# A change to a kernel

A Trainium2 kernel in raw Bass. Each change is traced through the code before it is run; then its result is given, and at the end why.

## The inputs

From the reference program:

~~~python
kernel_name = 'mk_decoder_postln_d4_seqx_r8_a9c818'
~~~

The reference program's inputs, by name, type and shape:

~~~text
x: float32 [16, 64, 128]
ctx_1024: float32 [16, 64, 128]
mask_BxSx1_ff1: float32 [16, 64, 1]
mask_BxS2_bk0: bool [16, 64]
mask_SxS2_bk1: bool [64, 64]
mask_Bx1xSxS2_ik1: int32 [16, 1, 64, 64]
L0_attn_Wq_w: float32 [128, 128]
L0_attn_Wq_b: float32 [128]
L0_attn_Wk_w: float32 [128, 128]
L0_attn_Wk_b: float32 [128]
L0_attn_Wv_w: float32 [128, 128]
L0_attn_Wv_b: float32 [128]
L0_attn_Wo_w: float32 [128, 128]
L0_attn_Wo_b: float32 [128]
L0_attn_Ww_w: float32 [16, 128]
L0_attn_Ww_b: float32 [16]
L0_attn_Wr_w: float32 [16, 128]
L0_attn_Wr_b: float32 [16]
L0_xattn_WQ: float32 [128, 128]
L0_xattn_bQ: float32 [128]
L0_xattn_WK: float32 [128, 128]
L0_xattn_bK: float32 [128]
L0_xattn_WV: float32 [128, 128]
L0_xattn_bV: float32 [128]
L0_xattn_WO: float32 [128, 128]
L0_xattn_bO: float32 [128]
L0_ffn_wqkv: float32 [2, 128, 1536]
L0_ffn_q_scale: float32 [2, 64]
L0_ffn_k_scale: float32 [2, 64]
L0_ffn_wo: float32 [2, 512, 128]
L0_ffn_ln_g: float32 [2, 128]
L0_ffn_ln_b: float32 [2, 128]
L0_ffn_w1: float32 [2, 128, 682]
L0_ffn_b1: float32 [2, 682]
L0_ffn_w2: float32 [2, 341, 128]
L0_ffn_b2: float32 [2, 128]
L1_attn_W_qkv: float32 [384, 128]
L1_xattn_Wq: float32 [128, 128]
L1_xattn_bq: float32 [128]
L1_xattn_Wk: float32 [128, 128]
L1_xattn_bk: float32 [128]
L1_xattn_Wv: float32 [128, 128]
L1_xattn_bv: float32 [128]
L1_xattn_Wo: float32 [128, 128]
L1_xattn_bo: float32 [128]
L1_ffn_scores: float32 [512, 8]
L1_ffn_expert_weights: float32 [512, 2]
L1_ffn_top_experts: int32 [512, 2]
L1_ffn_w1: float32 [128, 1024]
L1_ffn_w2: float32 [1024, 128]
L2_attn_W_in: float32 [128, 128]
L2_attn_b_in: float32 [128]
L2_attn_W_out: float32 [128, 128]
L2_attn_b_out: float32 [128]
L2_attn_decay: float32 []
L2_attn_mix: float32 []
L2_xattn_Wqkv: float32 [128, 384]
L2_xattn_bqkv: float32 [384]
L2_xattn_Wo: float32 [128, 128]
L2_xattn_bo: float32 [128]
L2_ffn_w_router: float32 [16, 128]
L2_ffn_gate_up_proj: float32 [16, 128, 512]
L2_ffn_down_proj: float32 [16, 256, 128]
L2_ffn_w_gate: float32 [256, 128]
L2_ffn_w_up: float32 [256, 128]
L2_ffn_w_down: float32 [128, 256]
L3_attn_W_q: float32 [128, 128]
L3_attn_W_k: float32 [128, 128]
L3_attn_W_v: float32 [128, 128]
L3_attn_W_o: float32 [128, 128]
L3_attn_b_o: float32 [128]
L3_attn_rel_emb: float32 [511, 8]
L3_xattn_Wq: float32 [128, 128]
L3_xattn_Wk: float32 [128, 128]
L3_xattn_Wv: float32 [128, 128]
L3_xattn_Wo: float32 [128, 128]
L3_ffn_Wg: float32 [8, 128]
L3_ffn_W1: float32 [8, 128, 512]
L3_ffn_b1: float32 [8, 512]
L3_ffn_W2: float32 [8, 512, 128]
L3_ffn_b2: float32 [8, 128]
~~~

## The kernel

This version passes the check below. Parts that the changes do not touch are left out, as marked.

~~~python
from contextlib import ExitStack
import numpy as np
import concourse.bass as bass
from concourse import mybir
ALU = mybir.AluOpType
ACT = mybir.ActivationFunctionType
F32 = mybir.dt.float32
I32 = mybir.dt.int32
U8 = mybir.dt.uint8
BF16 = mybir.dt.bfloat16
AX = mybir.AxisListType
P = 128
B, S = 16, 64
TOK = B * S
HALF = TOK // 2
NB = HALF // S
NT = HALF // P
MT = 2 * NT
# ... lines 19 to 23 left out
NE2, NF2 = 16, 256
NE3, NF3 = 8, 512
# ... lines 26 to 50 left out
class Tally:
    def __init__(self):
        self.count = {}
    def __call__(self, sem, n=1):
        self.count[id(sem)] = self.count.get(id(sem), 0) + n
        return self.count[id(sem)]
    def now(self, sem):
        return self.count.get(id(sem), 0)
# ... lines 59 to 157 left out
CHAIN_HALVES = ("dve.sc", "pool.ce", "act.ex", "pe.tu", "act.pt")
# ... lines 159 to 194 left out
def chain_jobs(stages):
    jobs, x_from = {}, -1
    for k, name in enumerate(stages):
# ... lines 198 to 204 left out
        for t in range(MT):
            for s_ in range(2 if name == "x2" else 1):
                for step, h, needs in chain_rows(name, t, s_):
# ... lines 208 to 210 left out
                    for n in needs:
                        own = h if step in CHAIN_HALVES else 1
# ... lines 213 to 218 left out
def chain_plan(stages):
# ... lines 220 to 248 left out
    for _ in jobs:
# ... lines 250 to 283 left out
        out[engine].append((what, name, (2 if name == "x2" else 1) * key[2] + key[3], key[2], key[3], key[4]))
    return out, max(end.values())
MIX0 = ["project", "scale", "state", "mix"]
STATE_BANK = ((4, 5), (3, 7))
BLOCKS = (TOK + NE2 * (P - 1)) // P
BATCHES = [(0, 4), (4, 16), (16, BLOCKS)]
# ... lines 290 to 296 stand in the diff
            gup, down, e3w1, e3w2, out):
    at, width = columns(FIRST + REST)
    eat, ewidth = columns(EARLY)
    n_first = sum(n for _, n in FIRST)
    RAWS, VS_WIDE, VS_NARROW = 3, 6, 4
    slots_x = nc.dram_tensor("slots_x", (BLOCKS * P, P + 1), F32, kind="Internal").ap()
# ... lines 303 to 309 stand in the diff
            return ctx.enter_context(nc.sbuf_tensor(name, shape, dt))
        def sem(name):
# ... lines 312 to 315 left out
        pairs = sb("pairs", [P, 4, HALF])
        X = sb("X", [P, MT, P])
        X1 = sb("X1", [P, MT, P])
        XB_id = sb("XB_id", [P, MT, P + 1])
# ... lines 320 to 331 left out
        ON = sb("ON", [P, 4, 2, P])
# ... lines 333 to 341 left out
        mixed = sb("mixed", [P, 3, P])
# ... lines 343 to 358 left out
        YF = sb("YF", [P, TOK])
# ... lines 360 to 365 left out
        zero = sb("zero", [P, P])
        ones = sb("ones", [P, P])
        tri = sb("tri", [P, P])
        newrow = sb("newrow", [P, NE2, MT])
        steps24 = sb("steps24", [P, BLOCKS + 1])
        full8 = sb("full8", [P, MT])
        slot = sb("slot", [P, MT], I32)
        owner = sb("owner", [P, BLOCKS + 1], I32)
        whose = sb("whose", [P, BLOCKS + 1])
        token_of = sb("token_of", [P, BLOCKS])
        upward = sb("upward", [P, 1])
        blk = sb("blk", [P, 3, NE3])
# ... lines 378 to 384 stand in the diff
        def w(name, a=0, b=None):
            o, n = at[name]
            return W[:, o + a:o + (n if b is None else b)]
# ... lines 388 to 399 left out
        lg, one, two, tmp, sig, gate = (
# ... lines 401 to 404 left out
        before = PM[:, :, :, :].rearrange("p a b q -> p (a b q)")[:, 0:(BLOCKS + 1) * NE2].rearrange("p (j e) -> p j e", e=NE2)
# ... lines 406 to 435 left out
        e2_w = room(0, NE2 * WIDE2, "p (e n) -> p e n", e=NE2)
        e3_w = room(0, NE3 * WIDE3, "p (e n) -> p e n", e=NE3)
        staged_w = [cap[:, 0].rearrange("p b k -> p (b k)"), cap[:, 1].rearrange("p b k -> p (b k)"),
# ... lines 439 to 444 stand in the diff
        H3 = [pairs[:, 1 + i, :] for i in range(3)]
        total_y = YF[:, :].rearrange("p (t n) -> p t n", t=MT)
        back_rows = [X1, HT[:, :, :].rearrange("p (t b) k -> p t (b k)", t=MT)]
        bank = [ctx.enter_context(nc.psum_tensor(f"bank{i}", [P, 512], F32)) for i in range(8)]
        first_in, rest_in, masks_in, f0_in, f1_in, g_in, e2_in, e3_in, wo_in = (sem(n) for n in (
            "first_in", "rest_in", "masks_in", "f0_in", "f1_in", "g_in", "e2_in", "e3_in", "wo_in"))
# ... lines 451 to 454 left out
        pool_init, init_dve, mixed_ready, mixed_full, quad_ready, masked = (sem(n) for n in (
# ... lines 456 to 488 left out
        score_ready, choice_ready, silu_ready, xe_ready, first_staged, xs_ready = (sem(n) for n in (
            "score_ready", "choice_ready", "silu_ready", "xe_ready", "first_staged", "xs_ready"))
        lg_ready, one_ready, slot_ready, mid_ready, block_ready = (sem(n) for n in (
            "lg_ready", "one_ready", "slot_ready", "mid_ready", "block_ready"))
        scattered, y_stored, gathered, token_in = (sem(n) for n in ("scattered", "y_stored", "gathered", "token_in"))
        xg_in = [sem(f"xg_in{i}") for i in range(2)]
        xg3_in = [(xg_in[0], 16), (xg_in[1], 16 * (len(BATCHES) - 1)), (f0_in, 16), (f1_in, 16), (g_in, 16), (token_in, 16)]
        b2_full, h3_full, staged = (sem(n) for n in ("b2_full", "h3_full", "staged"))
        h3_ready = sem("h3_ready")
        acc_ready, row_added = (sem(n) for n in ("acc_ready", "row_added"))
# ... lines 499 to 523 left out
        def bc(ap, shape, dim):
            return ap.unsqueeze(dim).to_broadcast(shape)
# ... lines 526 to 533 left out
        def _(sp):
# ... lines 535 to 543 left out
            sp.dma_start(X[:, :, :], xtok).then_inc(masks_in, 16)
            sp.dma_start(CT[:, :], ctxT).then_inc(masks_in, 16)
            sp.dma_start(ew2[:, :, :], exw[:, 0:NT, :]).then_inc(masks_in, 16)
            def output_weights(name):
                d, o = P // att[name]["heads"], at[f"{name}.o"][0]
                for c in range(2):
                    own = small[:, o:o + P].rearrange("(h c d) n -> c h d n", c=2, d=d)[c]
                    for b in range(2):
                        sp.dma_start(WO[b * S:(b + 1) * S, att[name]["i"] % 4, b, c, :], own).then_inc(wo_in, 16)
# ... lines 553 to 556 left out
            sp.wait_ge(ot_stored, 8)
            sp.dma_start(big[:, 0:a1], early[:, 0:a1]).then_inc(f0_in, 16)
            sp.dma_start(big[:, a1:a2], early[:, a1:a2]).then_inc(f1_in, 16)
# ... lines 560 to 569 stand in the diff
            for e in range(0, NE2, 4):
                sp.dma_start(e2_w[:, e:e + 4, 0:2 * NF2], gup[e:e + 4].rearrange("e p n -> p e n")).then_inc(e2_in, 16)
                for c in range(2):
# ... lines 573 to 584 left out
            for hh in range(2):
                sp.dma_start(X1[:, NT * hh:NT * hh + NT, :],
                             back_y[HALF * hh:HALF * (hh + 1), :].rearrange("(t p) n -> p t n", p=P)).then_inc(gathered, 16)
            for name in ATT[4:]:
                output_weights(name)
            for t in range(MT):
# ... lines 591 to 594 left out
                for b in (2 * t, 2 * t + 1):
# ... lines 596 to 598 left out
                    for c in range(2):
                        skew = bass.AP(tensor=scratch, offset=b * P * 512 + c * S * 512 + S - 1,
# ... lines 601 to 603 left out
            for e in range(0, NE3, 4):
                sp.dma_start(e3_w[:, e:e + 4, 0:NF3], e3w1[e:e + 4].rearrange("e p n -> p e n")).then_inc(e3_in, 16)
                for c in range(4):
# ... lines 607 to 621 stand in the diff
                if t % 2:
                    sp.wait_ge(restored, 2 * MT + t // 2 + 1)
                else:
                    sp.wait_ge(x_ready, LAST_NORM - MT + t // 2 + 1)
                sp.dma_start(out[:, t:t + 1, :], X[:, t:t + 1, :]).then_inc(out_sent, 16)
            sp.wait_ge(out_sent, 16 * MT)
        @block.tensor
        def _(pe):
# ... lines 630 to 637 left out
            ident = w("ident")
            pe.wait_ge(first_in, 32)
            for step, g in lagged(MIX0, 8):
# ... lines 641 to 644 left out
                if step == "state":
                    pe.wait_ge(vw_ready, due(vw_ready))
                    pe.transpose(fill(2, qT_ready)[:, 0:P], QK[:, j, 0:P], ident).then_inc(qT_full, 1)
                    pe.wait_ge(vj_ready, due(vj_ready))
                    for h in range(2):
                        r = slice(h * S, (h + 1) * S)
                        ps = fill(STATE_BANK[j][h], am_ready)
                        for d in (h, 1 - h):
                            own = slice(d * S, (d + 1) * S)
# ... lines 654 to 656 left out
                if step == "mix":
# ... lines 658 to 660 left out
                    for c in range(8):
                        for d in range(2):
                            own = slice(d * S, (d + 1) * S)
# ... lines 664 to 672 left out
            def x_to_features(src, t, b, used_by, said):
                pe.transpose(fill(b, used_by)[:, 0:P], src[:, t, :], ident).then_inc(said, 1)
            f1_at = {}
            def chain(part):
                at_ = {("x", t): f1_at[t] for t in f1_at if part == 1}
                for step, name, u, t, s_, h in planned[part]["pe"]:
# ... lines 679 to 691 left out
                    if step == "y" and not a:
# ... lines 693 to 708 left out
                        else:
                            pe.transpose(ps[:, 0:P], tile(YF, t), ident).then_inc(y_full, 1)
# ... lines 711 to 766 left out
                    if step == "fo":
                        pe.wait_ge(on_ready, at_["on", t])
                        pe.transpose(fill(BK["fo"], o_ready)[:, 0:P], OB[:, t % 4, :], ident).then_inc(folded, 1)
# ... lines 770 to 794 left out
            def early_logits(x_at):
                pe.wait_ge(xt_ready, x_at)
                ps = fill(0, lg_ready)
                for t in range(EARLY3):
                    last = mm(ps[:, t * NE3:(t + 1) * NE3], tile(XT, t), w("e3.r"), start=True, stop=True)
                last.then_inc(logit_full, 1)
            def early_ranks():
# ... lines 802 to 815 stand in the diff
                    pe.wait_ge(g_in, 16)
                    pe.wait_ge(xt_ready, x_at)
                mm(fill(BK[f"up{c % 2}"], chunk_ready)[:, :], early_w("g.w1", c * P, (c + 1) * P), half(XT, 0),
# ... lines 819 to 825 left out
            def first_ffn():
                for step, l, t, n in local["pe"]:
# ... lines 828 to 890 left out
                    if step == "hn":
                        pe.wait_ge(hn_ready, n + 1)
                        pe.transpose(fill(b_[0], h2_ready)[:, 0:P], res[:, t % 4, :], ident).then_inc(normed, 1)
# ... lines 894 to 908 left out
                    if step == "ag":
                        pe.wait_ge(yf_ready, n + 1)
                        pe.transpose(fill(b_[0], again_used)[:, 0:P], tile(YF, t), ident).then_inc(again_full, 1)
# ... lines 912 to 914 left out
                    if step == "fy":
                        pe.wait_ge(yf_ready, n + 1)
                        pe.transpose(fill(b_[0], y_used)[:, 0:P], tile(YF, t), ident).then_inc(y_full, 1)
# ... lines 918 to 929 left out
            def top1_ffn():
# ... lines 931 to 935 left out
                def take(j):
                    pe.wait_ge(xg_in[0 if j < BATCHES[0][1] else 1], 16 if j < BATCHES[0][1] else 16 * (len(BATCHES) - 1))
                    pe.transpose(fill(j % 2, xe_ready)[:, 0:P], XG[j], ident).then_inc(xe_full, 1)
# ... lines 939 to 952 left out
                pe.wait_ge(one_ready, 1)
# ... lines 954 to 957 left out
                mm(ps[:, 1, :, :], ones[:, :], chosen, start=True, stop=True).then_inc(rank_full, 1)
# ... lines 959 to 966 left out
            def top2_ffn():
                logits("e3.r", NE3, range(MT - 1, MT))
                pe.wait_ge(one_ready, 4)
                ps = fill(7, slot_ready)
                own = slice(2 * EARLY3, 2 * MT)
                incl = two[:, :, :].rearrange("p a b -> p (a b)").rearrange("p (e m) -> p e m", e=NE3)
                ranks = ps[:, 0:(MT - EARLY3) * NE2].rearrange("p (e m) -> p e m", e=NE3)
# ... lines 974 to 977 left out
                mm(fill(5, slot_ready)[:, 0:NE3], ones[:, :], incl[:, :, 2 * MT - 1], start=True, stop=True).then_inc(rank_full, 1)
                pe.wait_ge(one_ready, 5)
# ... lines 980 to 984 left out
                for hh in range(2):
# ... lines 986 to 989 left out
                    last.then_inc(b2_full, 1)
                def take(j):
                    group = [j >= a for a in XG_GROUPS[1:]].count(True)
                    pe.wait_ge(xg3_in[group][0], xg3_in[group][1] + 16 * (XG_GROUPS[group + 1] - XG_GROUPS[group]))
                    pe.transpose(fill(j % 2, xe_ready)[:, 0:P], XG3[j][:, 0:P], ident).then_inc(xe_full, 1)
# ... lines 995 to 1013 left out
            pe.wait_ge(init_dve, 1)
# ... lines 1015 to 1020 left out
        def _(act):
# ... lines 1022 to 1048 left out
            def chain(part):
                for step, name, u, t, s_, h in planned[part]["act"]:
# ... lines 1051 to 1090 left out
                    if step == "x":
# ... lines 1092 to 1096 left out
                        if name == "x3":
                            act.copy(XB[:, t, :], X[:, t, :]).then_inc(xs_ready, 1)
                            act.copy(XK[t // EARLY3][:, t % EARLY3, 0:P], X[:, t, :]).then_inc(xs_ready, 1)
                    if step == "ex" and name == "x3" and t == MT - 1 and h == 1:
                        act.wait_ge(logit_full, 2)
                        act.copy(lg[:, 0:EARLY3, 0:NE3], bank[0][:, 0:EARLY3 * NE3].rearrange("p (t e) -> p t e", t=EARLY3)).then_inc(lg_ready, 1)
# ... lines 1103 to 1187 left out
            def top1_ffn():
# ... lines 1189 to 1192 left out
                def fetch(j):
                    if j >= 4:
                        act.wait_ge(block_full, j - 3)
                    act.copy(first_w[j % 4], big[:, bass.ds(start[j], WIDE2)]).then_inc(first_staged, 1)
# ... lines 1197 to 1202 left out
                act.activation(sig[:, :, :], lg[:, :, :], ACT.Sigmoid).then_inc(score_ready, 1)
                act.wait_ge(one_ready, 2)
                for t in range(MT):
                    act.activation(XB[:, t, :], X[:, t, :], ACT.Copy, scale=col[:, 2, t:t + 1]).then_inc(xs_ready, 1)
                gates(0)
                act.wait_ge(slot_ready, 2)
# ... lines 1209 to 1218 left out
            def top2_ffn():
# ... lines 1220 to 1242 left out
                for hh in range(2):
# ... lines 1244 to 1247 left out
                    for t in (NT * hh + 1, NT * hh + 3):
                        act.wait_ge(rstd_ready, 13 * MT + hh + 1)
                        act.activation(X[:, t, :], total_y[:, t, :], ACT.Identity, bias=veps[:, t, :], scale=rstd[:, t, :]).then_inc(restored, 1)
# ... lines 1251 to 1259 left out
        def _(dve):
            due = Tally()
            def link(ins):
                ins.then_inc(dve_link, 1)
                dve.wait_ge(dve_link, due(dve_link))
            tt, ts, stt = dve.tensor_tensor, dve.tensor_scalar, dve.scalar_tensor_tensor
# ... lines 1266 to 1281 left out
                dve.tensor_copy(next_token[:, 1:P], w("ident", 0, P - 1))
                link(dve.memset(next_token[:, 0:1], 0.0))
                link(dve.memset(next_token[:, S:S + 1], 0.0))
            def fading():
# ... lines 1286 to 1288 left out
                ts(omix[:, :], w("mix"), -1.0, 1.0, ALU.mult, ALU.add).then_inc(init_dve, 1)
            def mask_x0():
# ... lines 1291 to 1295 left out
                ts(c0, c0, BIG, None, ALU.add).then_inc(masked, 1)
            def mask_x2():
# ... lines 1298 to 1300 left out
                ts(c1, c1, -1e9 / att["x2"]["scale"], None, ALU.add).then_inc(masked, 1)
            def mask_x3():
                link(ts(cap3, m_ik[:, :, :], 0.0, BIG, ALU.not_equal, ALU.mult))
                ts(cap3, cap3, -1e9 / att["x3"]["scale"], None, ALU.add).then_inc(masked, 1)
            def rank_tables():
                link(dve.memset(ones[:, :], 1.0))
                link(dve.tensor_tensor_scan(tri[:, :], ones[:, :], w("ident"), 0.0, ALU.mult, ALU.add))
                link(dve.tensor_tensor_scan(steps24[:, :], ones[:, 0:BLOCKS + 1], ones[:, 0:BLOCKS + 1], 0.0, ALU.mult, ALU.add))
                link(ts(full8[:, :], w("down8"), -float(P), float(P * MT), ALU.mult, ALU.add))
                link(dve.tensor_reduce(upward[:, :], tri[:, :], AX.X, ALU.add))
                link(ts(upward[:, :], upward[:, :], -1.0, float(P), ALU.mult, ALU.add))
                link(ts(token_of[:, :], steps24[:, 0:BLOCKS], float(P), upward[:, :], ALU.mult, ALU.add))
# ... lines 1313 to 1322 stand in the diff
                dve.wait_ge(mixed_full, 1)
                dve.tensor_copy(x2b[:, :], bank[2][:, 0:2]).then_inc(quad_ready, 1)
# ... lines 1325 to 1334 left out
            for step, g in lagged(MIX0, 8):
                j = g % 2
                if step == "project":
# ... lines 1338 to 1345 left out
                    ts(SS[:, j, :], SS[:, j, :], 1e-24, None, ALU.max).then_inc(ss0_ready, 1)
                if step == "scale":
# ... lines 1348 to 1357 left out
                    tt(VW[:, j, :].rearrange("p (h d) -> p h d", d=8),
                       Z[:, j, 256:384].rearrange("p (h d) -> p h d", d=8),
                       bc(SG[:, j, 0:16], [P, 16, 8], 2), ALU.mult).then_inc(vw_ready, 1)
                if step == "state":
                    if g >= 2:
                        dve.wait_ge(mix_full, g - 1)
                    for h in range(2):
                        dve.wait_ge(state_full, 2 * g + h + 1)
                        tt(AM[:, j, 4 * h:4 * h + 4, :], bank[STATE_BANK[j][h]][:, 0:4 * S].rearrange("p (s n) -> p s n", s=4),
                           bc(w("blocks", 0, S), [P, 4, S], 1), ALU.mult).then_inc(am_ready, 1)
                    if g in between:
                        between[g]()
            dve.wait_ge(init_dve, 1)
# ... lines 1371 to 1375 left out
            def finish(src, t, first=0):
                i = first + t % 4
                ts(X[:, t, :], src, mv[:, i, 0:1], rstd[:, i, :], ALU.subtract, ALU.mult).then_inc(x_ready, 1)
                norm_at[i] = due(x_ready)
            def own_norm_done(t, first=0):
                if first + t % 4 in norm_at:
                    dve.wait_ge(x_ready, norm_at[first + t % 4])
            def chain(part):
                used = {}
                xt_at = {}
                for step, name, u, t, s_, h in planned[part]["dve"]:
# ... lines 1387 to 1406 left out
                    if step == "sc":
# ... lines 1408 to 1411 left out
                        for b in (h,):
# ... lines 1413 to 1418 left out
                            if a["mask"] is None:
                                link(dve.tensor_reduce(top, sc, AX.X, ALU.max))
                                tt(dst, sc, bc(top, [P, 8, S], 2), ALU.subtract).then_inc(centered, 1)
# ... lines 1422 to 1435 left out
                            dve.tensor_reduce(top, dst, AX.X, ALU.max).then_inc(mx_ready, 1)
# ... lines 1437 to 1446 left out
                    if step == "re":
# ... lines 1448 to 1461 left out
                        elif name == "gelu":
                            dve.wait_ge(ew_ready, 1)
                            stt(out_, bank[BK["y"]][:, 0:P], ew[:, t:t + 1], X[:, t, :], ALU.mult, ALU.add).then_inc(y_used, 1)
# ... lines 1465 to 1481 left out
                        if step == "re" and t == MT - 1:
                            early_slots()
# ... lines 1484 to 1495 stand in the diff
                by_e = lambda v: v.rearrange("p (e t k) -> p e t k", e=NE3, k=2)
                dve.wait_ge(rank_full, 2)
                link(tt(by_e(place), by_e(bank[0][:, 0:n]), hot[:, early, :, :].rearrange("p t k e -> p e t k"), ALU.mult))
                link(dve.tensor_reduce(slotf[:, 0:2 * EARLY3], place.rearrange("p (e m) -> p m e", e=NE3), AX.X, ALU.add))
                dve.tensor_copy(slot3[:, 0:2 * EARLY3], slotf[:, 0:2 * EARLY3]).then_inc(slot_ready, 1)
            def first_ffn():
# ... lines 1502 to 1511 left out
                for step, l, t, n in local["dve"]:
# ... lines 1513 to 1517 left out
                    if step == "r1":
# ... lines 1519 to 1521 left out
                        ts(ss[:, t, :], ss[:, t, :], 1e-24, None, ALU.max).then_inc(ss_ready, 1)
# ... lines 1523 to 1532 left out
                    if step == "zq":
# ... lines 1534 to 1536 left out
                        tt(zr, zr, bc(rn[:, t, 0:8], [P, 8, S], 2), ALU.mult).then_inc(zr_ready, 1)
                    if step == "min":
# ... lines 1539 to 1541 left out
                        tt(sm[:, t % 2, :].rearrange("p (h k) -> p h k", h=8),
                           bank[LOCAL_BANK["sc"][0]][:, :].rearrange("p (h k) -> p h k", h=8),
                           bc(w("causal"), [P, 8, S], 1), ALU.min).then_inc(f_capped, 1)
# ... lines 1545 to 1586 left out
            def choose_first(dst, src, n, table, own=slice(0, MT), top=0):
                size = [P, own.stop - own.start, n]
                at, best, seen = tmp[:, own, 0:n], col[:, top, own], col[:, 1, own]
                link(dve.tensor_reduce(best, src, AX.X, ALU.max))
                link(tt(at, src, bc(best, size, 2), ALU.is_equal))
                link(tt(at, at, bc(table, size, 1), ALU.mult))
                link(dve.tensor_reduce(seen, at, AX.X, ALU.max))
                return tt(dst, at, bc(seen, size, 2), ALU.is_equal)
            def top1_ffn():
                dve.wait_ge(logit_full, 1)
                dve.tensor_copy(lg[:, :, :], bank[6][:, 0:MT * NE2].rearrange("p (t e) -> p t e", t=MT)).then_inc(lg_ready, 1)
                dve.wait_ge(lg_ready, 1)
                choose_first(one[:, :, :], lg[:, :, :], NE2, w("down16")).then_inc(one_ready, 1)
                dve.wait_ge(one_ready, 1)
                dve.wait_ge(score_ready, 1)
                link(tt(gate[:, :, :], one[:, :, :], sig[:, :, :], ALU.mult))
                dve.tensor_reduce(col[:, 2, :], gate[:, :, :], AX.X, ALU.add).then_inc(one_ready, 1)
                dve.wait_ge(rank_full, 1)
                upto, count = bank[7][:, 0:P], bank[7][:, P:2 * P]
                flat = lambda v: v.rearrange("p a b -> p (a b)")
# ... lines 1607 to 1619 left out
                ts(slot[:, :], col[:, 3, :], -1.0, None, ALU.add).then_inc(slot_ready, 1)
# ... lines 1621 to 1623 left out
                ts(owner[:, :], whose[:, :], float(NE2 - 1), float(WIDE2), ALU.min, ALU.mult).then_inc(slot_ready, 1)
# ... lines 1625 to 1638 left out
                def result(j):
                    dve.wait_ge(block_full, j + 1)
                    dve.tensor_copy(YB[j], bank[6 + j % 2][:, 0:P]).then_inc(block_ready, 1)
                for i in range(BLOCKS + 4):
                    for lag, work in ((4, result), (2, hidden), (0, copied)):
                        if 0 <= i - lag < BLOCKS:
                            work(i - lag)
# ... lines 1646 to 1654 stand in the diff
                link(choose_first(one8, l8, NE3, w("down8"), late, 2))
                link(stt(l8, one8, -BIG, l8, ALU.mult, ALU.add))
                link(choose_first(two8, l8, NE3, w("down8"), late))
                dve.wait_ge(one_ready, 3)
                flat = lambda v: v.rearrange("p a b -> p (a b)")
                dve.tensor_tensor_scan(flat(two[:, :, :]), flat(newrow[:, :, :]), flat(one[:, :, :]), 0.0, ALU.mult,
                                       ALU.add).then_inc(one_ready, 1)
                tt(col[:, 3, :], col[:, 0, :], col[:, 2, :], ALU.subtract).then_inc(lg_ready, 1)
                dve.wait_ge(rank_full, 3)
                n = (MT - EARLY3) * NE2
                place = flat(sig[:, :, :])[:, n:2 * n]
                by_e = lambda v: v.rearrange("p (e t k) -> p e t k", e=NE3, k=2)
                link(tt(by_e(place), by_e(bank[7][:, 0:n]), hot[:, late, :, :].rearrange("p t k e -> p e t k"), ALU.mult))
                link(dve.tensor_reduce(slotf[:, MT:2 * MT], place.rearrange("p (e m) -> p m e", e=NE3), AX.X, ALU.add))
# ... lines 1669 to 1674 stand in the diff
                link(dve.tensor_tensor_scan(until, ones[:, 0:NE3], need, 0.0, ALU.mult, ALU.add))
                over, start_of = (PM[:, :, :, :].rearrange("p a b q -> p (a b q)")[:, i * BLOCKS3 * NE3:(i + 1) * BLOCKS3 * NE3].rearrange(
                    "p (j e) -> p j e", e=NE3) for i in range(2))
                link(tt(over, bc(until, [P, BLOCKS3, NE3], 1), bc(steps24[:, 0:BLOCKS3], [P, BLOCKS3, NE3], 2), ALU.is_lt))
                link(tt(start_of, over, bc(until, [P, BLOCKS3, NE3], 1), ALU.mult))
                link(dve.tensor_reduce(whose[:, 0:BLOCKS3], over, AX.X, ALU.add))
                ts(owner[:, 0:BLOCKS3], whose[:, 0:BLOCKS3], float(NE3 - 1), float(WIDE3), ALU.min, ALU.mult)
# ... lines 1682 to 1688 stand in the diff
                link(ts(col[:, 5, :], col[:, 4, :], 1.0, None, ALU.add))
                link(dve.reciprocal(col[:, 5, :], col[:, 5, :]))
                link(tt(col[:, 6, :], col[:, 5, :], col[:, 4, :], ALU.mult))
                g8 = gate[:, :, 0:NE3]
# ... lines 1693 to 1727 stand in the diff
                    for t in range(NT * hh, NT * hh + NT):
                        last = stt(total_y[:, t, :], back_rows[k][:, t, :], col[:, 5 + k, t:t + 1], total_y[:, t, :], ALU.mult, ALU.add)
                    last.then_inc(row_added, 1)
# ... lines 1731 to 1733 left out
                for hh in range(2):
                    own = slice(NT * hh, NT * hh + NT)
# ... lines 1736 to 1741 left out
                    ts(rstd[:, own, :], mv[:, own, 1:2], EPS, None, ALU.add).then_inc(var_ready, 1)
                    dve.wait_ge(score_ready, 3 + hh)
                    stt(veps[:, own, :], mv[:, own, 0:1], -1.0, rstd[:, own, :], ALU.mult, ALU.mult).then_inc(rstd_ready, 1)
                    for t in range(NT * hh, NT * hh + NT, 2):
                        ts(X[:, t, :], total_y[:, t, :], mv[:, t, 0:1], rstd[:, t, :], ALU.subtract, ALU.mult).then_inc(x_ready, 1)
            chain(0)
            link(rotary(0))
            link(rotary(1))
            first_ffn()
            chain(1)
# ... lines 1752 to 1758 stand in the diff
        def _(pool):
            due = Tally()
            def link(ins):
                ins.then_inc(pool_link, 1)
                pool.wait_ge(pool_link, due(pool_link))
            tt, ts = pool.tensor_tensor, pool.tensor_scalar
# ... lines 1765 to 1770 left out
            pool.memset(ON[:, :, :, :], 0.0).then_inc(zeroed, 1)
# ... lines 1772 to 1787 left out
            def chain(part):
                normed = [name for name in CHAINS[part] if name != "g"]
                first = due.now(x_ready)
                for step, name, u, t, s_, h in planned[part]["pool"]:
                    if step == "xb":
                        k = normed.index(name)
                        if k:
                            pool.wait_ge(x_ready, first + (k - 1) * MT + t + 1)
                        if name == "top1":
                            pool.wait_ge(gathered, 16 * 2)
                        if name == "x0":
                            link(ts(XB[:, t, :], w("x0.bo"), m_tok[:, t:t + 1], None, ALU.mult))
                            tt(XB[:, t, :], X[:, t, :], XB[:, t, :], ALU.add).then_inc(xb_ready, 1)
                        else:
                            b = w("Abo") if name == "a0" else w("ema.bout") if name == "ema" else X1[:, t, :] if name == "top1" else w(
                                f"{name}.bo")
                            tt(XB[:, t, :], X[:, t, :], b, ALU.add).then_inc(xb_ready if name in ATT else xtail_ready, 1)
                    if step == "kv":
                        pool.wait_ge(k_copied, due(k_copied))
                        quad = quad16[:, :] if name != "x2" else quad32[:, 4 * s_:4 * s_ + 4]
                        tt(keys(u), bc(KS[:, u % 4, :], [P, 4, P], 1), bc(quad, [P, 4, P], 2), ALU.mult).then_inc(k_split, 1)
                    if step == "ce":
# ... lines 1810 to 1812 left out
                        tt(v, v, bc(mx[:, slot, :], [P, 8, S], 2), ALU.subtract).then_inc(pcentered, 1)
# ... lines 1814 to 1816 left out
                if part == 2:
                    pool.wait_ge(slot_ready, 3)
                    pool.wait_ge(e3_in, 16 * 12)
                    sent(0, 2 * EARLY3)
                due(x_ready, MT * len(normed))
            def sent(a, b):
                for m in range(a, b):
# ... lines 1824 to 1826 left out
                    pool.indirect_dma_start(slots3_x, bass.IndirectOffsetOnAxis(ap=slot3[:, m:m + 1], axis=0), row, None).then_inc(scattered, 16)
            def first_ffn():
                var_before = due.now(var_ready)
                due(var_ready, 3 * MT)
                for step, l, t, n in local["pool"]:
# ... lines 1832 to 1837 left out
                    if step == "zk":
# ... lines 1839 to 1841 left out
                        tt(zk, zk, bc(rn[:, t, 8:16], [P, 8, S], 2), ALU.mult).then_inc(zk_ready, 1)
                    if step == "ce":
                        pool.wait_ge(f_mx, n + 1)
                        v = sm[:, t % 2, :].rearrange("p (h k) -> p h k", h=8)
                        tt(v, v, bc(mx[:, t % 2, :], [P, 8, S], 2), ALU.subtract).then_inc(f_centered, 1)
                    if step == "pn":
                        pool.wait_ge(sum_ready, n + 1)
                        v = PR(t).rearrange("p (g k) -> p g k", g=8)
                        tt(v, v, bc(mx[:, 2 + t % 2, :], [P, 8, S], 2), ALU.mult).then_inc(pn_ready, 1)
# ... lines 1851 to 1859 left out
            tt(ew[:, :].unsqueeze(2), ew2[:, :, 0:1], ew2[:, :, 1:2], ALU.add).then_inc(ew_ready, 1)
            chain(1)
            pool.wait_ge(slot_ready, 1)
            pool.wait_ge(e2_in, 16 * 14)
            for t in range(MT):
# ... lines 1865 to 1870 stand in the diff
                pool.indirect_dma_start(back_y, bass.IndirectOffsetOnAxis(ap=token_of[:, j:j + 1].bitcast(I32), axis=0), YB[j],
                                        None).then_inc(y_stored, 16)
            chain(2)
            pool.wait_ge(slot_ready, 4)
            sent(2 * EARLY3, 2 * MT)
            for j in range(BLOCKS3):
# ... lines 1877 to 1879 left out
def tables():
# ... lines 1881 to 1894 left out
    two = lambda a: np.concatenate([a, a], 0)
# ... lines 1896 to 1919 left out
def kernel(**inputs):
# ... lines 1921 to 1944 left out
    for l in range(2):
        b1 = i["L0_ffn_b1"][l]
# ... lines 1947 to 1966 left out
    two = lambda v: cat([v, v], 0)
# ... lines 1968 to 1985 left out
    for n, a in arrays.items():
        arrays[n] = a = np.ascontiguousarray(a)
        args.append(nc.dram_tensor(n, a.shape, mybir.dt.from_np(a.dtype), kind="ExternalInput").ap())
# ... lines 1989 to 1992 left out
~~~

## The check

Each version is built for the chip and then run in the instruction-level simulator with its race detector on. The run must end, and the outputs must be finite and agree with the reference within bounds. A version can fail by a data race, a semaphore race, a deadlock, NaN or inf, wrong values, a read of memory that it has not written, or a refusal by the build. The simulator fills memory that was never written with NaN and refuses most reads of bytes that still belong to an earlier tile. The race detector takes semaphore waits and drains, with what follows from them, as order. Queue order serves between TensorE's matmuls and transposes, except in the row-tile case below; on another engine it does not order a compute instruction's write after an earlier compute instruction's read, whatever the distance. It also counts as data races, when nothing orders them, two engines on one PSUM bank and 32-partition quadrant, reads included; two matmuls from different row tiles of one tiling mode into one bank and quadrant; and two Pool instructions in which different Q7 cores both read or both write the same 16 partitions, the cores being counted from each operand's start partition. A wait on an engine's compute instruction covers its earlier compute instructions. Most reads of SBUF or PSUM bytes last written under another tensor's name are refused, padding included.

## Change 1, to the kernel above

~~~diff
--- before.py
+++ after.py
@@ -290,7 +290,9 @@
 WIDE2 = 3 * NF2
 BLOCKS3 = (2 * TOK + NE3 * (P - 1)) // P
 WIDE3 = 2 * NF3 + 4
-ROWS3 = NE3 * TOK + BLOCKS3 * P
+REGION3 = TOK + P
+ROWS3 = NE3 * REGION3 + BLOCKS3 * P
+SPARE3 = (BLOCKS3 + NE3) * P
 EARLY3 = MT // 2
 XG_GROUPS = [0, 1, 2, 3, 6, 10, BLOCKS3]
 def decoder(nc, small, early, xperm, xtok, ctxT, mrow, mcol, mtok, pad_rows, att_rows, ik_rows, exw,
@@ -303,7 +305,7 @@
     back_y = nc.dram_tensor("back_y", (TOK + BLOCKS * P, P), F32, kind="Internal").ap()
     slots3_flat = nc.dram_tensor("slots3_x", (ROWS3 * (P + 1),), F32, kind="Internal").ap()
     slots3_x = slots3_flat.rearrange("(r n) -> r n", n=P + 1)
-    back3_y = nc.dram_tensor("back3_y", (2 * TOK + ROWS3, P), F32, kind="Internal").ap()
+    back3_y = nc.dram_tensor("back3_y", (2 * TOK + SPARE3, P), F32, kind="Internal").ap()
     scratch = nc.dram_tensor("rel_scratch", (MB, P * 512), F32, kind="Internal")
     with ExitStack() as ctx:
         def sb(name, shape, dt=F32):
@@ -378,7 +380,8 @@
         slotf = sb("slotf", [P, 2 * MT])
         slot3 = sb("slot3", [P, 2 * MT], I32)
         b1s = sb("b1s", [P, 3, 4])
-        fill3 = sb("fill3", [P, ROWS3 // P])
+        padf = sb("padf", [P, NE3])
+        pad3 = sb("pad3", [P, NE3], I32)
         first3 = sb("first3", [P, BLOCKS3], I32)
         base3 = sb("base3", [P, NE3])
         trim = sb("trim", [P, P])
@@ -439,6 +442,8 @@
                     Q[:, :, :, :].rearrange("p a c q -> p (a c q)")[:, 0:2 * NF3]]
         XK = [VX32[:, :, :, :].rearrange("p a h d -> p (a h d)")[:, 0:EARLY3 * (P + 1)].rearrange("p (t n) -> p t n", t=EARLY3),
               HT[:, :, :].rearrange("p b k -> p (b k)")[:, 0:EARLY3 * (P + 1)].rearrange("p (t n) -> p t n", t=EARLY3)]
+        pads = [ON[:, :, :, :].rearrange("p t b n -> p (t b n)")[:, e * (P + 1):(e + 1) * (P + 1)] for e in range(NE3 - 1)] + [
+            mixed[:, :, :].rearrange("p j n -> p (j n)")[:, 0:P + 1]]
         hot = one[:, :, :].rearrange("p a b -> p (a b)").rearrange("p (e t k) -> p t k e", e=NE3, k=2)
         XG3 = [pr[:, :, :, :, :].rearrange("p z i b k -> p (z i b k)")[:, i * (P + 1):(i + 1) * (P + 1)] for i in range(15)] + [
             sm[:, :, :].rearrange("p z n -> p (z n)")[:, i * (P + 1):(i + 1) * (P + 1)] for i in range(BLOCKS3 - 15)]
@@ -560,10 +565,10 @@
             sp.dma_start(big[:, a2:ewidth], early[:, a2:ewidth]).then_inc(g_in, 16)
             sp.wait_ge(pool_init, 5)
             sp.dma_start(slots_x[:, 0:P].rearrange("(i p) n -> p i n", p=P), bc(zero[:, :], [P, BLOCKS, P], 1)).then_inc(e2_in, 16)
-            sp.dma_start(slots3_x[:, 0:P].rearrange("(i p) n -> p i n", p=P), bc(zero[:, :], [P, ROWS3 // P, P], 1)).then_inc(e3_in, 16)
+            sp.dma_start(slots3_x[NE3 * REGION3:, 0:P].rearrange("(i p) n -> p i n", p=P), bc(zero[:, :], [P, BLOCKS3, P], 1)).then_inc(e3_in, 16)
             sp.wait_ge(gelu_done, 1)
             sp.wait_ge(x_ready, 5 * MT + 1)
-            sp.dma_start(slots3_x[:, P:P + 1].rearrange("(i p) n -> p i n", p=P), fill3[:, :].unsqueeze(2),
+            sp.dma_start(slots3_x[NE3 * REGION3:, P:P + 1].rearrange("(i p) n -> p i n", p=P), token_of[:, 0:BLOCKS3].unsqueeze(2),
                          allow_slow_non_contiguous=True).then_inc(e3_in, 16)
             sp.dma_start(slots_x[:, P:P + 1].rearrange("(i p) n -> p i n", p=P), token_of[:, :].unsqueeze(2),
                          allow_slow_non_contiguous=True).then_inc(e2_in, 16)
@@ -607,15 +612,24 @@
                     sp.dma_start(e3_w[:, e:e + 4, NF3 + c * P:NF3 + (c + 1) * P], e3w2[e:e + 4, c * P:(c + 1) * P, :].rearrange(
                         "e p n -> p e n")).then_inc(e3_in, 16)
             sp.wait_ge(slot_ready, 5)
-            first = [sp.value_load(first3[0:1, j:j + 1], min_val=0, max_val=(ROWS3 - P) * (P + 1)) for j in range(BLOCKS3)]
+            last_row = (ROWS3 - P) * (P + 1)
+            def rows_at(start):
+                return slots3_flat[bass.ds(start, P * (P + 1))].rearrange("(p n) -> p n", n=P + 1)
+            for e in range(NE3):
+                sp.dma_start(rows_at(sp.value_load(pad3[0:1, e:e + 1], min_val=0, max_val=last_row)), pads[e]).then_inc(e3_in, 16)
+            sp.wait_ge(slot_ready, 6)
+            first = [sp.value_load(first3[0:1, j:j + 1], min_val=0, max_val=last_row) for j in range(4)]
             sp.wait_ge(scattered, 16 * MT * 3)
+            sp.wait_ge(e3_in, 16 * (12 + NE3))
             for j in range(BLOCKS3):
                 group = [j >= a for a in XG_GROUPS[1:]].count(True)
-                sp.dma_start(XG3[j], slots3_flat[bass.ds(first[j], P * (P + 1))].rearrange("(p n) -> p n", n=P + 1)).then_inc(xg3_in[group][0], 16)
+                sp.dma_start(XG3[j], rows_at(first[j])).then_inc(xg3_in[group][0], 16)
+                if j + 4 < BLOCKS3:
+                    first.append(sp.value_load(first3[0:1, j + 4:j + 5], min_val=0, max_val=last_row))
             sp.wait_ge(y_stored, 16 * (BLOCKS + BLOCKS3))
             for hh in range(2):
                 for k in range(2):
-                    a = k * (TOK + ROWS3) + HALF * hh
+                    a = k * (TOK + SPARE3) + HALF * hh
                     sp.dma_start(back_rows[k][:, NT * hh:NT * hh + NT, :],
                                  back3_y[a:a + HALF, :].rearrange("(t p) n -> p t n", p=P)).then_inc(rel_back[2 * hh + k], 16)
             for t in range(MT):
@@ -802,14 +816,11 @@
                 pe.wait_ge(one_ready, 3)
                 due(slot_ready)
                 ps = fill(0, slot_ready)
-                ranks = ps[:, 0:EARLY3 * NE2].rearrange("p (e t k) -> p e t k", e=NE3, k=2)
-                mm(ranks, tri[:, :], hot[:, 0:EARLY3, :, :].rearrange("p t k e -> p e t k"), start=True, stop=False)
-                ranks = ps[:, 0:EARLY3 * NE2].rearrange("p (e m) -> p m e", e=NE3)
-                for m in range(2 * EARLY3 - 1):
-                    n = 2 * EARLY3 - 1 - m
-                    own = hot[:, m // 2, m % 2, :]
-                    mm(ranks[:, m + 1:, :], ones[:, :], bc(own, [P, n, NE3], 1), start=False, stop=False)
-                mm(ps[:, 0:EARLY3 * NE2].rearrange("p (e m) -> p e m", e=NE3), ident, bc(base3[:, :], [P, NE3, 2 * EARLY3], 2),
+                incl = two[:, :, :].rearrange("p a b -> p (a b)").rearrange("p (e m) -> p e m", e=NE3)
+                ranks = ps[:, 0:EARLY3 * NE2].rearrange("p (e m) -> p e m", e=NE3)
+                mm(ranks, ident, bc(base3[:, :], [P, NE3, 2 * EARLY3], 2), start=True, stop=False)
+                mm(ranks, ones[:, :], incl[:, :, 0:2 * EARLY3], start=False, stop=False)
+                mm(ranks.rearrange("p e (t k) -> p e t k", k=2), trim[:, :], hot[:, 0:EARLY3, :, :].rearrange("p t k e -> p e t k"),
                    start=False, stop=True).then_inc(rank_full, 1)
             def gelu_up(c, x_at):
                 if c == 0:
@@ -1313,10 +1324,8 @@
                 ts(token_of[:, :].bitcast(I32), token_of[:, :], float(TOK - P), None, ALU.add)
                 ts(XB_id[:, :, P].bitcast(I32), full8[:, :], upward[:, :], None, ALU.add)
                 link(tt(trim[:, :], tri[:, :], ones[:, :], ALU.subtract))
-                link(ts(base3[:, :], w("down8"), -float(TOK), float(TOK * NE3 - 1), ALU.mult, ALU.add))
-                link(dve.tensor_tensor_scan(fill3[:, :], ones[:, 0:ROWS3 // P], ones[:, 0:ROWS3 // P], 0.0, ALU.mult, ALU.add))
-                link(ts(fill3[:, :], fill3[:, :], float(P), upward[:, :], ALU.mult, ALU.add))
-                ts(fill3[:, :].bitcast(I32), fill3[:, :], float(TOK - P), None, ALU.add)
+                link(ts(base3[:, :], w("down8"), -float(REGION3), float(REGION3 * NE3 - 1), ALU.mult, ALU.add))
+                link(ts(padf[:, :], w("down8"), -float(P), upward[:, :], ALU.mult, ALU.add))
                 link(dve.memset(newrow[:, :, :], 1.0))
                 link(dve.memset(newrow[:, :, 0:1], 0.0))
             def query_bias():
@@ -1484,12 +1493,17 @@
             early = slice(0, EARLY3)
             def early_first():
                 l8, one8 = lg[:, early, 0:NE3], hot[:, early, 0, :]
+                dve.memset(hot[:, EARLY3:MT, :, :], 0.0).then_inc(init_dve, 1)
                 dve.wait_ge(lg_ready, 2)
                 link(choose_first(one8, l8, NE3, w("down8"), early, 2))
                 stt(l8, one8, -BIG, l8, ALU.mult, ALU.add).then_inc(lg_ready, 1)
             def early_second():
                 dve.wait_ge(lg_ready, 3)
-                choose_first(hot[:, early, 1, :], lg[:, early, 0:NE3], NE3, w("down8"), early).then_inc(one_ready, 1)
+                flat = lambda v: v.rearrange("p a b -> p (a b)")
+                link(choose_first(hot[:, early, 1, :], lg[:, early, 0:NE3], NE3, w("down8"), early))
+                dve.wait_ge(init_dve, 3)
+                dve.tensor_tensor_scan(flat(two[:, :, :]), flat(newrow[:, :, :]), flat(one[:, :, :]), 0.0, ALU.mult,
+                                       ALU.add).then_inc(one_ready, 1)
             def early_slots():
                 n = EARLY3 * NE2
                 place = sig[:, :, :].rearrange("p a b -> p (a b)")[:, 0:n]
@@ -1646,9 +1660,8 @@
             def top2_ffn():
                 late = slice(EARLY3, MT)
                 l8, one8, two8 = lg[:, late, 0:NE3], hot[:, late, 0, :], hot[:, late, 1, :]
-                dve.memset(newrow[:, 1:NE2:2, 0:1], 1.0).then_inc(init_dve, 1)
-                ts(XK[1][:, :, P].bitcast(I32), XB_id[:, late, P].bitcast(I32), float(TOK + ROWS3), None, ALU.add).then_inc(init_dve, 1)
-                dve.wait_ge(init_dve, 3)
+                ts(XK[1][:, :, P].bitcast(I32), XB_id[:, late, P].bitcast(I32), float(TOK + SPARE3), None, ALU.add).then_inc(init_dve, 1)
+                dve.wait_ge(init_dve, 4)
                 dve.wait_ge(logit_full, 3)
                 dve.tensor_copy(l8, bank[6][:, EARLY3 * NE3:MT * NE3].rearrange("p (t e) -> p t e", t=MT - EARLY3)).then_inc(lg_ready, 1)
                 dve.wait_ge(lg_ready, 4)
@@ -1669,6 +1682,8 @@
                 dve.tensor_copy(slot3[:, MT:2 * MT], slotf[:, MT:2 * MT]).then_inc(slot_ready, 1)
                 dve.wait_ge(rank_full, 4)
                 count = bank[5][:, 0:NE3]
+                link(tt(padf[:, :], count, base3[:, :], ALU.add))
+                ts(pad3[:, :], padf[:, :], 1.0, float(P + 1), ALU.add, ALU.mult).then_inc(slot_ready, 1)
                 need, until, more = blk[:, 0, :], blk[:, 1, :], flat(sig[:, :, :])[:, 0:NE3 * MT].rearrange("p (e i) -> p e i", e=NE3)
                 link(tt(more, bc(count, [P, NE3, MT], 2), bc(full8[:, :], [P, NE3, MT], 1), ALU.is_gt))
                 link(dve.tensor_reduce(need, more, AX.X, ALU.add))
@@ -1682,7 +1697,7 @@
                 firstf = token_of[:, 0:BLOCKS3]
                 link(dve.tensor_reduce(firstf, start_of, AX.X, ALU.max))
                 link(tt(firstf, steps24[:, 0:BLOCKS3], firstf, ALU.subtract))
-                link(ts(whose[:, 0:BLOCKS3], whose[:, 0:BLOCKS3], float(TOK), -float(P), ALU.mult, ALU.add))
+                link(ts(whose[:, 0:BLOCKS3], whose[:, 0:BLOCKS3], float(REGION3), -float(P), ALU.mult, ALU.add))
                 link(stt(firstf, firstf, float(P), whose[:, 0:BLOCKS3], ALU.mult, ALU.add))
                 ts(first3[:, :], firstf, float(P + 1), None, ALU.mult).then_inc(slot_ready, 1)
                 dve.wait_ge(score_ready, 2)
@@ -1693,35 +1708,35 @@
                 link(tt(g8, hot[:, :, 0, :], bc(col[:, 5, :], [P, MT, NE3], 2), ALU.mult))
                 link(tt(two[:, :, 0:NE3], hot[:, :, 1, :], bc(col[:, 6, :], [P, MT, NE3], 2), ALU.mult))
                 tt(g8, g8, two[:, :, 0:NE3], ALU.add).then_inc(one_ready, 1)
-                dve.wait_ge(slot_ready, 5)
+                dve.wait_ge(slot_ready, 6)
                 start = []
                 def owner_of(j):
                     start.append(dve.value_load(owner[0:1, j:j + 1], min_val=0, max_val=(NE3 - 1) * WIDE3))
-                for j in range(5):
-                    owner_of(j)
-                for hh in range(2):
-                    dve.wait_ge(b2_full, hh + 1)
-                    tt(total_y[:, NT * hh:NT * hh + NT, :], bank[hh][:, :].rearrange("p (t n) -> p t n", t=NT),
-                       X[:, NT * hh:NT * hh + NT, :], ALU.add).then_inc(acc_ready, 1)
-                for j in range(5, 12):
-                    owner_of(j)
-                dve.wait_ge(e3_in, 16 * 12)
-                link(dve.tensor_copy(e3_w[:, :, 2 * NF3:WIDE3], w("e3.b1").rearrange("p (e c) -> p e c", e=NE3)))
                 def fetch(j):
                     if j >= 3:
                         dve.wait_ge(block_full, BLOCKS + j - 2)
                     dve.tensor_copy(b1s[:, j % 3, :], big[:, 2 * NF3:][:, bass.ds(start[j], 4)])
                     dve.tensor_copy(staged_w[j % 3], big[:, bass.ds(start[j], 2 * NF3)]).then_inc(staged, 1)
+                dve.wait_ge(e3_in, 16 * 12)
+                link(dve.tensor_copy(e3_w[:, :, 2 * NF3:WIDE3], w("e3.b1").rearrange("p (e c) -> p e c", e=NE3)))
+                for j in range(3):
+                    owner_of(j)
+                    fetch(j)
+                for hh in range(2):
+                    dve.wait_ge(b2_full, hh + 1)
+                    tt(total_y[:, NT * hh:NT * hh + NT, :], bank[hh][:, :].rearrange("p (t n) -> p t n", t=NT),
+                       X[:, NT * hh:NT * hh + NT, :], ALU.add).then_inc(acc_ready, 1)
+                for j in range(3, 12):
+                    owner_of(j)
                 def result(j):
                     dve.wait_ge(block_full, BLOCKS + j + 1)
                     dve.tensor_copy(YB[j], bank[4 + j % 2][:, 0:P]).then_inc(block_ready, 1)
-                for i in range(BLOCKS3 + 3):
+                for i in range(3, BLOCKS3 + 3):
                     if i < BLOCKS3:
                         fetch(i)
-                    if i + 12 < BLOCKS3:
-                        owner_of(i + 12)
-                    if i >= 3:
-                        result(i - 3)
+                    if i + 9 < BLOCKS3:
+                        owner_of(i + 9)
+                    result(i - 3)
                 dve.wait_ge(acc_ready, 2)
                 def add_rows(hh, k):
                     dve.wait_ge(rel_back[2 * hh + k], 32 * MB // 4 + 16)
@@ -1752,7 +1767,8 @@
             top1_ffn()
             link(rel_rows())
             mask_x3()
-            ts(XK[0][:, :, P].bitcast(I32), XB_id[:, 0:EARLY3, P].bitcast(I32), float(TOK + ROWS3), None, ALU.add)
+            dve.memset(newrow[:, 1:NE2:2, 0:1], 1.0).then_inc(init_dve, 1)
+            ts(XK[0][:, :, P].bitcast(I32), XB_id[:, 0:EARLY3, P].bitcast(I32), float(TOK + SPARE3), None, ALU.add)
             chain(2)
             top2_ffn()
         @block.gpsimd
@@ -1865,6 +1881,10 @@
                 pool.wait_ge(xs_ready, t + 1)
                 pool.indirect_dma_start(slots_x, bass.IndirectOffsetOnAxis(ap=slot[:, t:t + 1], axis=0), XB_id[:, t, :],
                                         None).then_inc(scattered, 16)
+            pool.memset(ON[:, :, :, :], 0.0)
+            link(pool.memset(mixed[:, 0:2, :], 0.0))
+            for e in range(NE3):
+                ts(pads[e][:, P:P + 1].bitcast(I32), padf[:, e:e + 1], float(TOK + SPARE3), None, ALU.add)
             pool.wait_ge(token_in, 16)
             for j in range(BLOCKS):
                 pool.wait_ge(block_ready, j + 1)
~~~

### Trace

1. The hunks in order.
   - Constants: `REGION3 = TOK + P` = 1152, `ROWS3` = 8·1152 + 23·128, `SPARE3` = 31·128 = 3968. `back3_y` shrinks.
   - `fill3` goes; `padf`, `pad3` and the `pads` views (`ON`, `mixed`) come.
   - SP: `slots3_x` is filled only in its tail. Eight pad DMAs add to `e3_in`. `first3` is read after `slot_ready` 6, four loads ahead.
   - PE: early ranks use three matmuls over `two`/`hot` in bank 0.
   - DVE: tables change; `hot` late half is cleared; an early scan is added; `init_dve` is renumbered; `slot_ready` gains an increment; the `e3_in` wait and the first fetches move earlier.
   - Pool: it clears `ON` and `mixed` and writes the pad ids.

2. Addresses. `tri` sums to 128-p, so `upward` = p. With `base3` giving e·1152-1 (`down8` = 8-e), `padf` first holds -128(8-e)+p. Adding `float(TOK + SPARE3)` gives ids from TOK+23·128 up to TOK+SPARE3-1. Block ids are TOK+128j+p, j<23, below that. The second copy starts at TOK+SPARE3. The ranges are disjoint.

3. Are the pads long enough? `pad3` = (count + e·1152 - 1 + 1)·129. A region's last block ends at most 127 rows past count, and 128 pad rows are written. The worst case, count = 1024, ends exactly at 1152. The largest offset is about 1.2 million, exact in fp32 and under `last_row`. Unowned blocks get `whose` = 8, hence rows from 8·1152 on, which the tail fill covers.

4. Early ranks. `ones` over `incl` gives inclusive totals through tile m; `trim` = `tri` - `ones` subtracts the rows below in that tile; `base3` goes in first with `start=True` over all 128 columns. The totals equal the removed chain. The scan resets every 16 elements because `dve.memset(newrow[:, 1:NE2:2, 0:1], 1.0)` now runs before `chain(2)`.

5. `init_dve`: fading gives 1, `newrow` 2, `hot` 3, `XK[1]` 4. The waits for 3 and 4 match. `one_ready` still reaches 3 once, on the scan. The later scan overwrites `two` after `rank_full` 2 was waited for in `early_slots`, so PE's read of `incl` is over.

6. Does the new `slot_ready` 5 release bank 5 too soon? `more` still reads `count` in bank 5 after it. PE's printed next step waits for `one_ready` 5, which DVE issues after `ts(first3...)` raised `slot_ready` to 6, so reuse of the bank comes after the read.

7. Pool writes of the pads. `link(pool.memset(mixed[:, 0:2, :], 0.0))` waits and thereby covers the `ON` memset before the id writes. 7·129 = 903 fits in `ON`'s 1024, and 129 in the 256 cleared columns of `mixed`. The id writes carry no increment, but Pool's `chain(2)` adds follow them, carry `xb_ready`/`xtail_ready`, and feed the chain that leads to `slot_ready` 5; SP's reads are therefore behind them. The same chain orders DVE's second write of `padf` after Pool's read. Whether `x3` in `chain(2)` writes `ON` stands on left-out lines.

8. `e3_in`. Two fills (zeros and ids) plus two groups of one up DMA and four down DMAs make 2 + 2·5 = 12 DMAs, 192 in all. Both old waits, Pool's `pool.wait_ge(e3_in, 16 * 12)` and DVE's `dve.wait_ge(e3_in, 16 * 12)`, were for the full total. Now `sp.dma_start(rows_at(...), pads[e]).then_inc(e3_in, 16)` adds eight, so the total is 320. Can a pad increment help meet a wait for 192?

9. SP's order: the weight DMAs, then `sp.wait_ge(slot_ready, 5)`, then the pads. Nothing there waits for the weights. Issue order does not help: the Trainium skill's DMA page says completion is not FIFO per issuing engine, and that two DMAs in flight on one semaphore can let a later one's increments fill an earlier one's count.

10. Does `slot_ready` 5 imply that the 12 have landed? Its printed chain on DVE is `init_dve` 4, `logit_full` 3, `lg_ready` 4, `one_ready` 3, `rank_full` 3, `rank_full` 4. PE's printed part there multiplies `ones`, `incl` and router weights, none of which is `e3_w`. DVE's own `e3_in` wait stands after `slot_ready` 6. Pool's stands at the end of `chain(2)`, followed by `sent(0, 2 * EARLY3)`, whose `scattered` counts are awaited by SP only after the pads are issued. No printed line puts either wait before the pad issue.

11. By numbers: with 11 of 12 landed the count is 176. SP, released by `slot_ready` 5, sends pad 0; its 16 bring 192. DVE's wait passes, and `fetch(0)` can copy from `e3_w` while a weight DMA is still landing. Pool's wait has the same freedom. SP's `sp.wait_ge(e3_in, 16 * (12 + NE3))` is for the full 320, but it stands after the pads and guards only the gathers. Other streams here split semaphores by group (`xg3_in`, with six), so each wait asks for all increments that may be in flight; this one no longer does.

12. The remaining places. Fetches 0 to 2 now precede `b2_full`; they write `b1s` and `staged_w` without needing `block_full`, and PE's `b2` needs nothing from DVE later than `one_ready` 5, already given, so no cycle forms. `owner_of` loads 0–2, 3–11, then i+9 from i = 3, so start[j] always exists when `fetch(j)` uses it. SP's `first` runs four ahead, so `first[j]` exists too.

13. Weighing. The numbers, ids and banks hold. The fault that stands is `e3_in`: waits for 192 that pad increments, unordered with them, can meet. It holds on the printed order, whichever DMA lands first in one run. A left-out wait for the weights ahead of `slot_ready` 5 would close it, and `ON` in `x3` is the other open point. The forecast is a semaphore race on `e3_in`.

Verdict before the run: it fails with a semaphore race (chance of passing: 27 in 100).

### Result

The version failed with a semaphore race.

~~~text
SemaphoreRace: SP (I-235) increments semaphore 107:e3_in from 192 to 208 and is not ordered after Pool (I-15198)'s wait for it >= 192, which can be met by SP (I-213) (incremented it to 48), SP (I-214) (incremented it to 64), SP (I-215) (incremented it to 80), SP (I-216) (incremented it to 96), SP (I-217) (incremented it to 112), SP (I-218) (incremented it to 128), SP (I-219) (incremented it to 144), SP (I-220) (incremented it to 160), SP (I-221) (incremented it to 176), SP (I-222) (incremented it to 192) and also by SP (I-214) (incremented it to 64), SP (I-215) (incremented it to 80), SP (I-216) (incremented it to 96), SP (I-217) (incremented it to 112), SP (I-218) (incremented it to 128), SP (I-219) (incremented it to 144), SP (I-220) (incremented it to 160), SP (I-221) (incremented it to 176), SP (I-222) (incremented it to 192) and this update: on hardware the wait may pass after eithe
~~~

## Trying a fix

Steps 8 to 11 found this fault: the first pad DMA, I-235, takes `e3_in` from 192 to 208, and its 16 can replace those of weight DMA I-213 in Pool's wait I-15198. The cut message names only Pool; DVE's wait for 192 is alike. Pads must follow all 12 DMAs.

~~~diff
--- before.py
+++ after.py
@@ -613,4 +613,5 @@
                         "e p n -> p e n")).then_inc(e3_in, 16)
             sp.wait_ge(slot_ready, 5)
+            sp.wait_ge(e3_in, 16 * 12)
             last_row = (ROWS3 - P) * (P + 1)
             def rows_at(start):
~~~

SP waits for the full 192 before any pad, so every pad increment is ordered after the increments that Pool's and DVE's waits count. The wait needs only the 12 DMAs that SP issued earlier, so no cycle forms, and the total stays 320. The remaining risk is a second fault further on: the gathers, the earlier fetches into `staged_w`, or `ON` written again on left-out lines. These look sound on the printed order, so a pass is likely. Chance of passing: 85 in 100.

The patched version passed the check.

The run confirms that the added `sp.wait_ge(e3_in, 16 * 12)` closes the race in the simulator; the patched version was not run on a chip. It cures the fault, as each pad now follows all 12 DMAs. It gives up the overlap of the pads with weight DMAs still landing. A separate semaphore for the pads would have kept it, so "Pads must follow all 12 DMAs" holds only while the pads share `e3_in` and the older waits stay at 192. The pass does not test the change's other hunks alone.

## Why change 1 failed

The deciding rule is the check's: an increment that a wait did not count, but that could fill in for one it counted, is safe only when ordered after that wait, or after the increments that it counted. The Trainium skill's DMA page gives the ground: DMAs in flight on one semaphore can fill each other's count. Before the change, 192 was the semaphore's whole total, so no later increment existed. A chip would be exposed too, as the page reports stale data from such sharing on trn2.

The trace in hindsight. One figure in step 4 is false, though nothing turned on it: `base3` goes in over 64 columns, not 128, since `EARLY3 * NE2` is 4·16. Steps 8 to 11 decided the case. Step 11 works its example on the DVE wait and adds that Pool's "has the same freedom"; the message names Pool's. Step 13 left open "A left-out wait for the weights"; the result shows that none orders the pads after them. Step 7 left `ON` in `x3` open; the patched version keeps the `pads` views and passes, so no write of `ON` there does harm that the check sees.

To carry over. When a change adds DMA increments to a semaphore that already has waits, check that the new increments are counted by each older wait (its value raised to the new total), or are ordered after that wait or after the increments which that wait counts, or give the new DMAs a semaphore of their own; a later wait for the new total protects only what follows it.
